# A change to a kernel

A Trainium2 kernel in raw Bass. Each change is traced through the code before it is run; then its result is given, and at the end why.

## The inputs

From the reference program:

~~~python
kernel_name = 'mk_vit_tower_postln_d1_tok_img2048_r4_b4a069'
~~~

The reference program's inputs, by name, type and shape:

~~~text
x: float32 [8, 256, 64, 2]
L0_tok_log_dt: float32 [256]
L0_tok_log_w_real: float32 [256, 64]
L0_tok_w_imag: float32 [256, 64]
L0_attn_w_qkv: float32 [1536, 512]
L0_attn_wo: float32 [512, 512]
L0_attn_lambda_q1: float32 [32]
L0_attn_lambda_q2: float32 [32]
L0_attn_lambda_k1: float32 [32]
L0_attn_lambda_k2: float32 [32]
L0_attn_gamma: float32 [512]
L0_attn_beta: float32 [512]
L0_ffn_gate_w: float32 [64, 512]
L0_ffn_gu_w: float32 [64, 256, 512]
L0_ffn_dp_w: float32 [64, 512, 128]
L0_ffn_sh_gate_w: float32 [128, 512]
L0_ffn_sh_up_w: float32 [128, 512]
L0_ffn_sh_down_w: float32 [512, 128]
L0_ffn_sh_gate1_w: float32 [1, 512]
~~~

## The kernel

This version passes the check below. Parts that the changes do not touch are left out, as marked.

~~~python
import concourse.bass as bass
from concourse import mybir
from contextlib import ExitStack
import math
import numpy as np
F32 = mybir.dt.float32
F32R = mybir.dt.float32r
BF16 = mybir.dt.bfloat16
I32 = mybir.dt.int32
U32 = mybir.dt.uint32
ACT = mybir.ActivationFunctionType
ALU = mybir.AluOpType
AX = mybir.AxisListType
P = 128
BATCH, SEQ, MODES, LEN = 8, 256, 64, 512
TOK = BATCH * SEQ
TILES = TOK // P
FCH = LEN // P
FINE = 64
COARSE = LEN // FINE
ROUND = 1.5 * 2.0 ** 23
TURN = 6.2831845
INV_TURN = 1.0 / (2.0 * math.pi)
CONST = {}
def const_table():
    parts = {}
# ... lines 27 to 35 left out
    for name, f in (("q", scaler), ("k", np.float32(1))):
        c = np.concatenate([cos, cos], 1) * f
        s = np.concatenate([-sin, sin], 1) * f
        for u in range(2):
# ... lines 40 to 46 stand in the diff
    parts["phase_v"] = (0.25 - 0.25 * half)[:, None]
    parts["phase_a"] = (0.25 + 0.25 * half)[:, None]
    parts["phase_b"] = (0.50 + 0.25 * half)[:, None]
    parts["minus_half"] = np.full((P, 1), -0.5)
# ... lines 51 to 57 left out
class Steps:
    def __init__(self, sem):
        self.sem, self.start, self.n = sem, 0, 0
# ... lines 61 to 64 left out
    def wait(self, engine, n=None):
        engine.wait_ge(self.sem, self.start + (self.n if n is None else n))
def bc(ap, axis, n):
    a = ap.unsqueeze(axis)
    shape = list(a.shape)
    shape[axis] = n
    return a.to_broadcast(shape)
def tok_phase(nc, w_qkv, wq, wq_loaded, c_in, log_dt, lwr, wim, consts_in, consts, hT):
    HB = 16
    NB = SEQ // HB
    with ExitStack() as ctx:
        sb = lambda n, s, d=F32: ctx.enter_context(nc.sbuf_tensor("a_" + n, s, d))
        sem = lambda n: ctx.enter_context(nc.semaphore("a_" + n))
# ... lines 78 to 80 left out
        dt, ew, dr, di, ti, e, th, rs, rc, s_, c_, qr, qi, tmp = [sm[:, i, :] for i in range(14)]
        tmpb, w2, wi2, er, ei = ldt[:], lw[:], tmp, th, dt
        U = sb("U", [P, 4, SEQ, COARSE])
        mag, ta, tb, work = [U[:, i] for i in range(4)]
        A, B = sb("A", [P, SEQ, COARSE]), sb("B", [P, SEQ, COARSE])
        EV = sb("EV", [P, SEQ, FINE])
        tT, t2, kk, V = [U[:, i].rearrange("p (t h x) a -> p t h (x a)", t=2, h=HB) for i in range(4)]
# ... lines 88 to 92 left out
        angle, phased, rounded, residue, sine = sem("angle"), sem("phased"), sem("rounded"), sem("residue"), sem("sine")
        v_ready, g2_ready, g_ready, products, evac = sem("v"), sem("g2"), sem("g"), sem("products"), sem("evac")
        exps_in, exps = sem("exps_in"), sem("exps")
        g1_free, b_steps = sem("g1"), sem("coarse_b")
        cst = lambda n: consts[:, CONST[n][0]:CONST[n][0] + CONST[n][1]]
        EB = 32
        with nc.Block() as block:
            @block.sync
            def _(sp):
                sp.dma_start(ldt[:], log_dt.partition_broadcast(P)).then_inc(loaded, 16)
                halves = (slice(0, P // 2), slice(P // 2, P))
                for half in halves:
                    sp.dma_start(lw[half, :], lwr).then_inc(loaded, 16)
                    sp.dma_start(wi[half, :], wim).then_inc(loaded, 16)
                sp.dma_start(consts[:], consts_in).then_inc(loaded, 16)
                for half in halves:
                    for r in range(2):
                        sp.dma_start(C[half, r], c_in[r]).then_inc(c_loaded, 16)
                loads_weights(sp, w_qkv, wq, 0).then_inc(wq_loaded, 16)
            @block.gpsimd
            def _(pool):
# ... lines 114 to 120 stand in the diff
                nc.gpsimd.tensor_tensor(bt, ta, bc(qi, 2, COARSE), ALU.mult).then_inc(b_steps, 1)
                pool.wait_ge(b_steps, 2)
                nc.gpsimd.tensor_tensor(B[:], B[:], bt, ALU.subtract).then_inc(b_steps, 1)
# ... lines 124 to 126 left out
                with nc.gpsimd.Fori(0, NB // 2) as i:
                    for par in range(2):
# ... lines 129 to 135 stand in the diff
            def _(dve):
                st = Steps(dve_s)
                V_ = nc.vector
                def do(ins, wait=True):
                    st.inc(ins)
                    if wait:
                        st.wait(dve)
# ... lines 143 to 192 left out
                dve.wait_ge(exps, SEQ // EB)
                with V_.Fori(0, NB // 2) as i:
                    for par in range(2):
                        n = i * 2 + par
                        hs = bass.ds(n * HB, HB)
                        dve.wait_ge(rounded, n + 1)
                        V_.scalar_tensor_tensor(kk[:, par], kk[:, par], ROUND, t2[:, par], ALU.subtract, ALU.subtract).then_inc(residue, 1)
                        dve.wait_ge(products, n)
                        V_.tensor_tensor(G[:, par], bc(C[:, 0, hs], 2, COARSE), bc(A[:, hs], 3, BATCH), ALU.mult).then_inc(g1_free, 1)
# ... lines 202 to 205 left out
                        V_.tensor_tensor(V[:, par], kk[:, par], EV[:, hs], ALU.mult).then_inc(v_ready, 1)
            @block.scalar
            def _(act):
# ... lines 209 to 213 left out
                A_.activation(e, dr, ACT.Exp, scale=-1.0).then_inc(act_s, 1)
# ... lines 215 to 252 left out
            def _(pe):
                pe.sem_inc(products, 1)
                pe.sem_inc(evac, 1)
                with nc.tensor.Fori(0, NB // 2) as i:
                    for par in range(2):
                        n = i * 2 + par
                        pe.wait_ge(g_ready, n + 2)
                        pe.wait_ge(v_ready, n + 2)
                        pe.wait_ge(evac, n)
                        for h in range(HB):
                            for odd in range(2):
                                ins = nc.tensor.matmul(ps[64 * odd:64 * odd + 64, par, h], V[:, par, h],
                                                       G[:, par, h].rearrange("p (j o) c -> p o j c", o=2)[:, odd],
                                                       start=True, stop=True)
                        ins.then_inc(products, 1)
# ... lines 268 to 270 left out
def attention_phase(nc, hT, y, wq, wq_loaded, w_qkv, lambdas, consts):
    UN = 2 * HEADS
    with ExitStack() as ctx:
        sb = lambda n, s, d=F32: ctx.enter_context(nc.sbuf_tensor("b_" + n, s, d))
        sem = lambda n: ctx.enter_context(nc.semaphore("b_" + n))
        pb = lambda n, s: ctx.enter_context(nc.psum_tensor("b_" + n, s, F32))
        cst = lambda n: consts[:, CONST[n][0]:CONST[n][0] + CONST[n][1]]
        W = [wq, sb("wk", [P, FCH, LEN]), sb("wv", [P, FCH, LEN])]
# ... lines 279 to 306 left out
        def walk(engine, slot):
            for j in range(LAG):
                slot(0, 0, j)
            with engine.Fori(0, BATCH // 2 - 1) as i:
                for j in range(LAG, HEAD_PAIRS):
                    slot(i * 2, 0, j)
                for j in range(HEAD_PAIRS):
                    slot(i * 2 + 1, 1, j)
                for j in range(LAG):
                    slot(i * 2 + 2, 0, j)
            for j in range(LAG, HEAD_PAIRS):
                slot(BATCH - 2, 0, j)
            for j in range(HEAD_PAIRS + LAG):
                slot(BATCH - 1, 1, j)
# ... lines 321 to 330 left out
        with nc.Block() as block:
            @block.sync
            def _(sp):
                for x in (1, 2):
                    load = loads_weights(sp, w_qkv, W[x], x)
                    load.then_inc(wkv_loaded[x - 1], 16)
                    if x == 1:
                        for i, l in enumerate(lambdas):
                            sp.dma_start(lam[:, i, :], l.partition_broadcast(P)).then_inc(lam_loaded, 16)
# ... lines 340 to 364 left out
                V_.tensor_copy(maskb[:, 0:P], cst("before")).then_inc(setup, 1)
# ... lines 366 to 498 left out
            def _(pe):
# ... lines 500 to 525 left out
                def scores(m, j, g, par):
# ... lines 527 to 534 left out
                    T_.matmul(out, identb[:], bc(mask, 1, 2), start=False, stop=True, skip_group_check=True).then_inc(s_scores, 1)
                def slot(c, par, j):
                    now, mixed, turned = behind(c, par, j, 0), behind(c, par, j, 2), behind(c, par, j, LAG)
                    begin, mid, end = pieces(PE_PIECES, c, j)
# ... lines 539 to 593 left out
PE_PIECES, DVE_PIECES, ACT_PIECES = {}, {}, {(0, START): [("take",)]}
# ... lines 595 to 608 left out
        put(PE_PIECES, PLAN["turns"][_n][_i], "turn", *divmod(_n, 2), _i)
EXPERTS, TOPK, INTER = 64, 8, 128
# ... lines 611 to 616 stand in the diff
        sem = lambda n: ctx.enter_context(nc.semaphore("c_" + n))
        pb = lambda n, s: ctx.enter_context(nc.psum_tensor("c_" + n, s, F32))
        cst = lambda n: consts[:, CONST[n][0]:CONST[n][0] + CONST[n][1]]
        Wo = sb("Wo", [P, FCH, LEN])
# ... lines 621 to 629 left out
        hs = sb("hs", [P, 2, FCH, P])
        z = sb("z", [P, LEN])
        zT = sb("zT", [P, FCH, P])
        h1 = sb("h1", [P, LEN])
        h1T = sb("h1T", [P, FCH, P])
        bn, mv, rstd = sb("bn", [P, 6]), sb("mv", [P, 2]), sb("rstd", [P, 2])
        top, topi, topf = sb("top", [P, TOPK]), sb("topi", [P, TOPK], U32), sb("topf", [P, TOPK])
        negtop, wsum = sb("negtop", [P, 1]), sb("wsum", [P, 2])
        onehot, picked = sb("onehot", [P, TOPK, EXPERTS]), sb("picked", [P, TOPK, EXPERTS])
# ... lines 639 to 655 stand in the diff
        rooted, h1_kept, h1_turned, h1_taken, joint = (sem(n) for n in ("root", "h1_kept", "h1_turned", "h1_taken", "joint"))
        s_ex, s_w8, counted, i_turned, i_taken, down, ended = (
            sem(n) for n in ("ex", "w8", "counted", "i_turned", "i_taken", "down", "ended"))
        h1_stored, listed = [sem("h1_stored0"), sem("h1_stored1")], [sem("listed0"), sem("listed1")]
        passed, passed_p, passed_s = sem("passed"), sem("passed_pool"), sem("passed_sync")
        LOADS = 16 * 3
        FIRST, LAST, RAMP = -1, TILES + 2, 5
        def walk(engine, step):
            turns = (TILES - 2 - (FIRST + RAMP)) // 2
            for c in range(FIRST, FIRST + RAMP):
                step(0, c)
            with engine.Fori(0, turns) as i:
                for c in (FIRST + RAMP, FIRST + RAMP + 1):
                    step(i * 2, c)
            for c in range(FIRST + RAMP + 2 * turns, LAST + 1):
                step(0, c)
        def tile(base, c, off):
            n = c + off
            if isinstance(base, int) and not 0 <= n < TILES:
                return None
            return base + n, n % 2, (not isinstance(base, int)) or n >= 2
        with nc.Block() as block:
            @block.sync
            def _(sp):
                sp.dma_start(Wo[:], d["wo"].rearrange("(j p) n -> p j n", p=P)).then_inc(loaded, 16)
                for i, n in enumerate(("gamma", "beta")):
                    for u in range(2):
# ... lines 683 to 694 stand in the diff
                    if late:
                        sp.wait_ge(h1_stored[par], (n - par) * 8)
                    sp.dma_start(h1_out[:, bass.ds(n, 1)], y[:, bass.ds(n, 1)]).then_inc(h1_stored[par], 16)
                store(0, 0, False)
                store(1, 1, False)
                with nc.sync.Fori(1, TILES // 2) as i:
                    for par in range(2):
# ... lines 702 to 711 stand in the diff
                def step(base, c):
                    if t := tile(base, c, 0):
                        n, _, _ = t
                        pool.wait_ge(s_ln, n * LN + 3)
                        nc.gpsimd.tensor_tensor(rstd[:, 1:2], rstd[:, 0:1], cst("minus_half"), ALU.pow).then_inc(rooted, 1)
                    if t := tile(base, c, -2):
                        n, par, _ = t
                        pool.wait_ge(s_rk, n * RK + RK)
                        pool.sem_inc(passed_p, 1)
# ... lines 721 to 727 stand in the diff
            @block.vector
            def _(dve):
                V_ = nc.vector
                st = Steps(setup)
                def do(s, ins, wait=True, alone=False):
                    s.inc(ins)
                    if wait:
                        s.wait(dve)
                    if alone:
                        dve.sem_inc(passed, 1)
                do(st, V_.tensor_copy(beforeb[:], cst("before")), False)
# ... lines 739 to 745 stand in the diff
                dve.sem_inc(passed, 1)
                for t in range(TILES):
                    do(st, V_.bn_aggr(tok_mv[:, t], bna[:, t]), False)
                assert st.n == TOKEN_STATS
                st.wait(dve)
# ... lines 751 to 766 left out
                def step(base, c):
                    if t := tile(base, c, -2):
# ... lines 769 to 772 left out
                        dve.sem_inc(passed, 1)
# ... lines 774 to 778 left out
                        do(q, V_.tensor_tensor(onehot[:], bc(cst("experts"), 1, TOPK), bc(topf[:], 2, EXPERTS), ALU.is_equal))
# ... lines 780 to 815 left out
                    if t := tile(base, c, -2):
# ... lines 817 to 819 left out
                        kept = lambda x: x[:, bass.ds(n * TOPK, TOPK)]
                        dve.wait_ge(counted, n + 1)
                        do(q, V_.tensor_tensor(R[:], pC[:, 0:EXPERTS], carry, ALU.add))
# ... lines 823 to 833 stand in the diff
                        assert q.n == RK
                        V_.tensor_scalar(kept(rw), kept(rw), wsum[:, 1:2], None, ALU.mult)
                    if t := tile(base, c, 0):
# ... lines 837 to 851 left out
            def _(act):
                A_ = nc.scalar
                def residual(n, par, late):
                    if late:
                        act.wait_ge(joined, n - 1)
                    A_.activation(hs[:, par], hT[:, :, bass.ds(n * P, P)], ACT.Copy).then_inc(hs_taken, 1)
                def step(base, c):
                    first = isinstance(base, int)
                    if t := tile(base, c, -1):
# ... lines 861 to 864 left out
                        A_.activation(h1[:], y[:, bass.ds(n, 1)].rearrange("p o n -> p (o n)"), ACT.Copy).then_inc(h1_kept, 1)
                    if t := tile(base, c, -2):
# ... lines 867 to 874 left out
                        A_.activation(rw[:, bass.ds(n * TOPK, TOPK)], top[:], ACT.Exp, bias=negtop[:], accum_out=wsum[:, 0:1]).then_inc(s_w8, 1)
# ... lines 876 to 882 left out
                    if t := tile(base, c, -1):
# ... lines 884 to 887 left out
                        A_.activation(h1T[:].rearrange("p j n -> p (j n)"), pX[:], ACT.Copy).then_inc(h1_taken, 1)
# ... lines 889 to 896 left out
            def _(pe):
# ... lines 898 to 900 left out
                T_.matmul(pC[:, 0:2 * TILES], cst("group"), tok_mv[:].rearrange("p t a -> p (t a)"), start=True, stop=True).then_inc(group, 1)
                pe.wait_ge(setup, SPREAD)
                T_.matmul(pC[:, 0:TILES], cst("group"), diff[:], start=True, stop=True).then_inc(group, 1)
                pe.wait_ge(loaded, LOADS)
                def step(base, c):
                    first = isinstance(base, int)
# ... lines 907 to 933 left out
                    if t := tile(base, c, -2):
# ... lines 935 to 939 left out
                        T_.matmul(pC[:, EXPERTS:2 * EXPERTS], onesb[:], chosen[:], start=True, stop=True).then_inc(counted, 1)
# ... lines 941 to 958 left out
                walk(T_, step)
TOKEN_STATS = 3 + 3 * TILES
# ... lines 961 to 972 stand in the diff
    with ExitStack() as ctx:
        sb = lambda n, s, dt=F32: ctx.enter_context(nc.sbuf_tensor("d_" + n, s, dt))
        sem = lambda n: ctx.enter_context(nc.semaphore("d_" + n))
# ... lines 976 to 990 stand in the diff
        X = sb("X", [P, RING, LEN])
        XT = sb("XT", [P, 2, LEN])
# ... lines 993 to 1000 stand in the diff
        st_s = sem("setup")
        listg, turned, ready = [sem("list_rows0"), sem("list_rows1")], sem("rows_turned"), sem("tables")
        wl = [sem(f"weights{u}") for u in range(RING)]
        xl = [sem(f"gathered{u}") for u in range(RING)]
# ... lines 1005 to 1020 stand in the diff
        with nc.Block() as block:
            @block.vector
            def _(dve):
                V_ = nc.vector
                st = Steps(st_s)
                def do(ins, wait=True):
                    st.inc(ins)
                    if wait:
                        st.wait(dve)
                do(V_.tensor_scalar(nt[:], keep["counts"], 1.0 / P, (P - 1.0) / (2 * P), ALU.mult, ALU.add))
# ... lines 1031 to 1034 left out
                while s < EXPERTS:
                    do(V_.tensor_copy(cum[:, 1 - a, 0:s], cum[:, a, 0:s]), False)
# ... lines 1037 to 1044 stand in the diff
                for g in range(2):
                    do(V_.tensor_scalar(behind[:, g], incl, tt[:, g:g + 1], None, ALU.is_le), False)
                st.wait(dve)
                do(V_.tensor_tensor(picked[:, 0], behind[:], bc(nt[:], 1, 2), ALU.mult), False)
                do(V_.tensor_tensor(picked[:, 1], behind[:], bc(used[:], 1, 2), ALU.mult), False)
                do(V_.tensor_reduce(et[:], behind[:], AX.X, ALU.add))
                do(V_.tensor_reduce(bt[:], picked[:, 0], AX.X, ALU.add), False)
                do(V_.tensor_reduce(ring[:], picked[:, 1], AX.X, ALU.add), False)
                do(V_.tensor_scalar(et[:], et[:], float(EXPERTS - 1), None, ALU.min))
                do(V_.tensor_tensor(new[:], tt[:], bt[:], ALU.is_equal), False)
                do(V_.tensor_tensor(tt[:], tt[:], bt[:], ALU.subtract), False)
                do(V_.tensor_scalar(ringf[:], ring[:], 1.0 / RING, -HALF, ALU.mult, ALU.add))
                do(V_.scalar_tensor_tensor(rowf[:], et[:], float(TOK // P), tt[:], ALU.mult, ALU.add), False)
                do(V_.tensor_scalar(ringf[:], ringf[:], ROUND, ROUND, ALU.add, ALU.subtract))
                do(V_.tensor_scalar(rowi[:], rowf[:], float(EXPERTS * TOK // P - 1), None, ALU.min), False)
                do(V_.scalar_tensor_tensor(ring[:], ringf[:], -float(RING), ring[:], ALU.mult, ALU.add))
                assert st.n == ROWS, st.n
                do(V_.tensor_scalar(livef[:, 0:1], incl[0:1, EXPERTS - 1:], 1.0 / RING, -1.0 / RING - HALF, ALU.mult, ALU.add))
                do(V_.tensor_scalar(livef[:, 1:2], livef[:, 0:1], ROUND, ROUND, ALU.add, ALU.subtract))
                do(V_.tensor_copy(live[:], livef[:, 1:2]), False)
                dve.wait_ge(turned, 1)
                for i, bank in enumerate(table_banks):
                    do(V_.tensor_copy(tab[:, i], bank), False)
                for g in range(2):
# ... lines 1069 to 1075 stand in the diff
                    dve.wait_ge(s_ex, t + 1)
                    if not (isinstance(t, int) and t < 2):
# ... lines 1078 to 1085 left out
                def out(t, u, late=True):
                    dve.wait_ge(dn, t + (1 + RING))
# ... lines 1088 to 1113 stand in the diff
            def _(pool):
                G_ = nc.gpsimd
                pool.wait_ge(st_s, ROWS)
                rows_view = d["lists"].rearrange("(r n) a -> r (n a)", n=P)
                for g in range(2):
                    G_.indirect_dma_start(rows[:, g], None, rows_view,
                                          bass.IndirectOffsetOnAxis(ap=rowi[:, g:g + 1], axis=0)).then_inc(listg[g], 16)
# ... lines 1121 to 1140 stand in the diff
                turn_of(SURE, 0)
                with G_.Fori(SURE // 2, TURNS // 2) as i:
                    with G_.If(i * 2 < end + 1):
# ... lines 1144 to 1155 stand in the diff
                        e = sp.value_load(tab[0:1, 0, bass.ds(t, 1)], min_val=0, max_val=EXPERTS - 1)
                        new = sp.value_load(tab[0:1, 1, bass.ds(t, 1)], min_val=0, max_val=1)
                        at = sp.value_load(tab[0:1, 2, bass.ds(t, 1)], min_val=0, max_val=RING - 1)
                        if not head:
# ... lines 1160 to 1178 stand in the diff
                def x_evac(t, u):
                    act.wait_ge(xt, t + 1)
                    A_.activation(XT[:, u % 2], pX[:, u % 2], ACT.Copy).then_inc(xte, 1)
# ... lines 1182 to 1188 left out
                def turn_of(i, head=False):
                    for u in range(RING):
                        t = i * RING + u
                        x_evac(t + 1, (u + 1) % RING)
                        exps(t, u)
                        if not (head and u == 0):
                            i_evac(t - 1, (u - 1) % RING)
                act.wait_ge(ready, 1)
                end = last_turn(act)
# ... lines 1198 to 1202 left out
            def _(pe):
                T_ = nc.tensor
                pe.wait_ge(st_s, ROWS)
# ... lines 1206 to 1209 left out
                for g in range(2):
                    pe.wait_ge(st_s, ROWS + 7 + g)
                    T_.transpose(pX[:, 0, g * P:(g + 1) * P], rowsf[:, g], ident).then_inc(turned, 1)
                pe.wait_ge(ready, 1)
                pe.sem_inc(dn, RING)
                def x_turn(t, u):
                    pe.wait_ge(xl[u], ((t - u) * PER + 16))
# ... lines 1217 to 1220 left out
                    ins.then_inc(xt, 1)
# ... lines 1222 to 1235 left out
                def down(t, u, at):
                    pe.wait_ge(ite, t + 1)
                    if not (isinstance(t, int) and t < 2):
                        pe.wait_ge(yr, t - 1)
                    T_.matmul(pY[:, u % 2], interT[:, u % 2],
                              W[:, bass.ds(at, 1), FCH * 2 * INTER:WCOLS].rearrange("p o n -> p (o n)"), start=True, stop=True).then_inc(dn, 1)
                def place(t):
                    return pe.value_load(tab[0:1, 2, bass.ds(t, 1)], min_val=0, max_val=RING - 1)
                def turn_of(i, head=False):
                    for u in range(RING):
                        t = i * RING + u
                        x_turn(t + 1, (u + 1) % RING)
                        gate_up(t, u, place(t))
                        if not (head and u < 2):
                            down(t - 2, (u - 2) % RING, place(t - 2))
                        if not (head and u == 0):
                            i_turn(t - 1, (u - 1) % RING)
                end = last_turn(pe)
                x_turn(0, 0)
                turn_of(0, head=True)
                walk(T_, turn_of, end)
                for u in (RING - 2, RING - 1):
                    t = end * RING + u
# ... lines 1259 to 1306 stand in the diff
                    if wait:
                        st.wait(dve)
# ... lines 1309 to 1316 stand in the diff
                    V_.tensor_copy(sta[:, par, 5:6], acc[:, par, 0:1]).then_inc(used, 1)
                    do(V_.bn_stats(bn[:], acc[:, par]))
                    dve.sem_inc(passed_v, 1)
                    do(V_.bn_aggr(sta[:, par, 0:2], bn[:]))
                    do(V_.tensor_scalar(sta[:, par, 2:3], sta[:, par, 1:2], EPS, None, ALU.add))
                    do(V_.reciprocal(sta[:, par, 3:4], sta[:, par, 2:3]))
                    dve.wait_ge(root, n + 1)
                    do(V_.scalar_tensor_tensor(sta[:, par, 5:6], sta[:, par, 0:1], -1.0, sta[:, par, 4:5], ALU.mult, ALU.mult), False)
                    assert st.n == PE_
# ... lines 1326 to 1331 left out
            def _(act):
                def tile(n, par, head):
                    act.wait_ge(sv, n * PE_ + (TOPK + 5))
                    nc.scalar.activation(sta[:, par, 4:5], sta[:, par, 3:4], ACT.Sqrt).then_inc(root, 1)
                    act.wait_ge(sv, n * PE_ + PE_)
                    if not head:
                        act.wait_ge(stored[par], (n - par) * 8)
                    nc.scalar.activation(o[:, par], acc[:, par], ACT.Identity, bias=sta[:, par, 5:6], scale=sta[:, par, 4:5]).then_inc(outr, 1)
                tile(0, 0, True)
                tile(1, 1, True)
                with nc.scalar.Fori(1, TILES // 2) as i:
                    tile(i * 2, 0, False)
                    tile(i * 2 + 1, 1, False)
# ... lines 1345 to 1355 stand in the diff
    with ExitStack() as ctx:
# ... lines 1357 to 1364 stand in the diff
        tok_phase(nc, d["w_qkv"], wq, wq_loaded, d["c"], d["log_dt"], d["log_w_real"], d["w_imag"], d["consts"], consts_sb, hT)
        y = ctx.enter_context(nc.sbuf_tensor("y", [P, TILES, LEN], F32))
# ... lines 1367 to 1396 left out
~~~

## The check

Each version is built for the chip and then run in the instruction-level simulator with its race detector on. The run must end, and the outputs must be finite and agree with the reference within bounds. A version can fail by a data race, a semaphore race, a deadlock, NaN or inf, wrong values, a read of memory that it has not written, or a refusal by the build. The simulator fills memory that was never written with NaN and refuses most reads of bytes that still belong to an earlier tile.

## Change 1, to the kernel above

~~~diff
--- before.py
+++ after.py
@@ -40,7 +40,8 @@
             parts[f"cos_{name}{u}"] = c[u * P:(u + 1) * P]
             parts[f"sin_{name}{u}"] = s[u * P:(u + 1) * P]
     row = lambda v: np.broadcast_to(np.asarray(v, np.float64), (P, len(v)))
-    parts["fine"] = row(np.arange(FINE))
+    parts["count"] = row(np.arange(P))
+    parts["choice"] = p[:, None] * 8 + np.arange(8)[None, :]
     parts["coarse"] = row(np.arange(COARSE) * FINE)
     parts["experts"] = row(np.arange(64))
     half = (p >= 64) * 1.0
@@ -114,7 +115,7 @@
                 pool.wait_ge(dve_s, 3)
                 for i in range(SEQ // EB):
                     hs = slice(i * EB, (i + 1) * EB)
-                    nc.gpsimd.tensor_tensor(EV[:, hs], bc(dr[:, hs], 2, FINE), bc(cst("fine"), 1, EB), ALU.mult).then_inc(exps_in, 1)
+                    nc.gpsimd.tensor_tensor(EV[:, hs], bc(dr[:, hs], 2, FINE), bc(cst("count")[:, 0:FINE], 1, EB), ALU.mult).then_inc(exps_in, 1)
                 bt = G2[:].rearrange("p t h a c -> p (t h a c)").rearrange("p (s a) -> p s a", a=COARSE)
                 pool.wait_ge(dve_s, SCALED)
                 nc.gpsimd.tensor_tensor(B[:], tb, bc(qr, 2, COARSE), ALU.mult).then_inc(b_steps, 1)
@@ -129,7 +130,7 @@
                         n = i * 2 + par
                         hs = bass.ds(n * HB, HB)
                         pool.wait_ge(phased, n + 1)
-                        nc.gpsimd.tensor_tensor(tT[:, par], bc(di[:, hs], 2, FINE), bc(cst("fine"), 1, HB), ALU.mult).then_inc(angle, 1)
+                        nc.gpsimd.tensor_tensor(tT[:, par], bc(di[:, hs], 2, FINE), bc(cst("count")[:, 0:FINE], 1, HB), ALU.mult).then_inc(angle, 1)
                         pool.wait_ge(g_ready, n + 1)
                         nc.gpsimd.tensor_tensor(G2[:, par], bc(C[:, 1, hs], 2, COARSE), bc(B[:, hs], 3, BATCH), ALU.mult).then_inc(g2_ready, 1)
             @block.vector
@@ -611,6 +612,7 @@
 EPS = 1e-5
 UP, GATE, GATE1 = 64, 192, 320
 JOINT = 321
+SPARE = 128
 def mix_phase(nc, hT, y, keep, d, consts):
     with ExitStack() as ctx:
         sb = lambda n, s, dt=F32: ctx.enter_context(nc.sbuf_tensor("c_" + n, s, dt))
@@ -639,17 +641,18 @@
         chosen = sb("chosen", [P, EXPERTS], BF16)
         R = sb("R", [P, EXPERTS])
         posf, pos = sb("posf", [P, TOPK]), sb("pos", [P, 2, TOPK], I32)
-        tok = sb("tok", [P, TILES], I32)
-        tokc = sb("tokc", [P, 2, 1], I32)
+        entry = sb("entry", [P, TILES * TOPK], I32)
+        entryc = sb("entryc", [P, 2, TOPK], I32)
         ex, rc, inter = sb("ex", [P, INTER + 1]), sb("rc", [P, 2, INTER + 1]), sb("inter", [P, INTER])
         interT = sb("interT", [P, INTER])
         beforeb, onesb = sb("beforeb", [P, P], BF16), sb("onesb", [P, P], BF16)
-        zero = sb("zero", [P, EXPERTS * TOK // P], I32)
+        empty = sb("empty", [P, EXPERTS * TOK // P], I32)
+        pad = sb("pad", [SPARE // TOPK, LEN])
         pA = pb("pA", [P, 2, LEN])
         pZ, pX, pR, pC, pI, pD = (pb(n, [P, LEN]) for n in ("pZ", "pX", "pR", "pC", "pI", "pD"))
-        rw, ranks, experts, carry = keep["rw"], keep["ranks"], keep["experts"], keep["counts"]
+        rw, carry = keep["rw"], keep["counts"]
         loaded, gb_loaded, setup, group, grooted = sem("loaded"), sem("gb_loaded"), sem("setup"), sem("group"), sem("group_rstd")
-        zeroed, listed0, spared = sem("zeroed"), sem("list_zero"), sem("spare_zero")
+        emptied, listed0, padded = sem("emptied"), sem("list_empty"), sem("padded")
         s_z, s_ln, s_rt, s_si, s_rk = (sem("dve_" + n) for n in ("z", "norm", "route", "silu", "rank"))
         Z, LN, RT, SI, RK = 2, 4, 6, 4, 7
         z_turned, z_taken, hs_taken, joined = sem("z_turned"), sem("z_taken"), sem("hs_taken"), sem("wo")
@@ -683,12 +686,10 @@
                         sp.dma_start(gb[:, i, u], d[n].rearrange("(u p a) -> u p a", p=P, a=2)[u]).then_inc(gb_loaded, 16)
                 sp.dma_start(Wj[:], d["w_joint"].rearrange("(j p) n -> p j n", p=P)).then_inc(loaded, 16)
                 sp.dma_start(Wd[:], d["sh_down"]).then_inc(loaded, 16)
-                sp.wait_ge(zeroed, 1)
-                sp.dma_start(d["lists"].rearrange("(p n) a -> p (n a)", p=P), zero[:]).then_inc(listed0, 16)
-                sp.wait_ge(listed0, 16)
-                spare = d["slots"].rearrange("(t p) n -> p t n", p=P)[:, TOK * TOPK // P:]
-                sp.dma_start(spare, bc(zero[:, 0:LEN].bitcast(F32), 1, EXPERTS)).then_inc(spared, 16)
-                h1_out = d["h1"].rearrange("(t p) n -> p t n", p=P)
+                sp.wait_ge(emptied, 2)
+                sp.dma_start(d["lists"].rearrange("(p n) a -> p (n a)", p=P), empty[:]).then_inc(listed0, 16)
+                sp.dma_start(d["h1"][TOK:, :], pad[:]).then_inc(padded, 16)
+                h1_out = d["h1"][0:TOK, :].rearrange("(t p) n -> p t n", p=P)
                 def store(n, par, late):
                     sp.wait_ge(s_ln, n * LN + LN)
                     sp.sem_inc(passed_s, 1)
@@ -702,10 +703,12 @@
                         store(i * 2 + par, par, True)
                 for par in range(2):
                     sp.wait_ge(h1_stored[par], 16 * TILES // 2)
-                sp.wait_ge(spared, 16)
+                sp.wait_ge(padded, 16)
             @block.gpsimd
             def _(pool):
-                nc.gpsimd.memset(zero[:], 0).then_inc(zeroed, 1)
+                nc.gpsimd.tensor_scalar(empty[:].rearrange("p (t s) -> p t s", s=P), bc(cst("count"), 1, EXPERTS * TOK // P // P),
+                                        float(TOK * TOPK), None, ALU.add).then_inc(emptied, 1)
+                nc.gpsimd.memset(pad[:], 0).then_inc(emptied, 1)
                 pool.wait_ge(setup, GVAR)
                 nc.gpsimd.tensor_tensor(grstd[:], gvar[:], cst("minus_half").to_broadcast([P, TILES]), ALU.pow).then_inc(grooted, 1)
                 pool.wait_ge(listed0, 16)
@@ -721,7 +724,7 @@
                         for k in range(TOPK):
                             nc.gpsimd.indirect_dma_start(
                                 d["lists"], bass.IndirectOffsetOnAxis(ap=pos[:, par, k:k + 1], axis=0),
-                                tokc[:, par], None).then_inc(listed[par], 16)
+                                entryc[:, par, k:k + 1], None).then_inc(listed[par], 16)
                 walk(nc.gpsimd, step)
                 for par in range(2):
                     pool.wait_ge(listed[par], 16 * TOPK * TILES // 2)
@@ -739,7 +742,7 @@
                 do(st, V_.tensor_copy(onesb[:], cst("ones")), False)
                 do(st, V_.memset(carry, 0.0), False)
                 for t in range(TILES):
-                    do(st, V_.tensor_scalar(tok[:, t:t + 1], cst("lane"), float(P * t), None, ALU.add), False)
+                    do(st, V_.tensor_scalar(entry[:, t * TOPK:(t + 1) * TOPK], cst("choice"), float(P * TOPK * t), None, ALU.add), False)
                 for t in range(TILES):
                     do(st, V_.bn_stats(bna[:, t], y[:, t]), False)
                 st.wait(dve)
@@ -823,11 +826,9 @@
                         do(q, V_.tensor_tensor(carry, pC[:, EXPERTS:2 * EXPERTS], carry, ALU.add), False)
                         do(q, V_.tensor_tensor(picked[:], onehot[:], bc(R[:], 1, TOPK), ALU.mult))
                         do(q, V_.tensor_reduce(posf[:], picked[:], AX.X, ALU.add))
-                        V_.tensor_copy(kept(ranks), posf[:])
-                        V_.tensor_copy(kept(experts), topf[:])
                         if late:
                             dve.wait_ge(listed[par], (n - par) * 8 * TOPK)
-                        do(q, V_.tensor_copy(tokc[:, par], tok[:, bass.ds(n, 1)]), False)
+                        do(q, V_.tensor_copy(entryc[:, par], kept(entry)), False)
                         dve.wait_ge(s_w8, n + 1)
                         do(q, V_.reciprocal(wsum[:, 1:2], wsum[:, 0:1]), False)
                         do(q, V_.scalar_tensor_tensor(pos[:, par], topf[:], float(TOK), posf[:], ALU.mult, ALU.add))
@@ -961,12 +962,10 @@
 SPREAD, GVAR = TOKEN_STATS + 4, TOKEN_STATS + 5
 def keeps(nc, ctx):
     sb = lambda n, s, dt=F32: ctx.enter_context(nc.sbuf_tensor("k_" + n, s, dt))
-    return dict(rw=sb("rw", [P, TILES * TOPK])[:], ranks=sb("ranks", [P, TILES * TOPK])[:],
-                experts=sb("experts", [P, TILES * TOPK])[:], slots=sb("slots", [P, TILES * TOPK])[:], counts=sb("counts", [P, EXPERTS])[:])
+    return dict(rw=sb("rw", [P, TILES * TOPK])[:], counts=sb("counts", [P, EXPERTS])[:])
 MAX_TILES = TOK * TOPK // P + EXPERTS
 RING = 8
-PAIRS = TILES * TOPK
-EACH = PAIRS // (TOK * TOPK // P // RING)
+LAG_STORE = 12
 WCOLS = FCH * 2 * INTER + LEN
 def expert_phase(nc, keep, d, consts):
     NT = MAX_TILES
@@ -976,15 +975,15 @@
         pb = lambda n, s: ctx.enter_context(nc.psum_tensor("d_" + n, s, F32))
         cst = lambda n: consts[:, CONST[n][0]:CONST[n][0] + CONST[n][1]]
         ident = cst("ident")
-        nt, cum, first, used = sb("nt", [P, EXPERTS]), sb("cum", [P, 2, EXPERTS]), sb("first", [P, EXPERTS]), sb("used", [P, EXPERTS])
+        nt, cum, used = sb("nt", [P, EXPERTS]), sb("cum", [P, 2, EXPERTS]), sb("used", [P, EXPERTS])
         behind, picked = sb("behind", [P, 2, EXPERTS]), sb("picked", [P, 2, 2, EXPERTS])
         et, bt, tt, new, ring, ringf = (sb(n, [P, 2]) for n in ("et", "bt", "tt", "new", "ring", "ringf"))
         rowf = sb("rowf", [P, 2])
         rowi = sb("rowi", [P, 2], I32)
         rows = sb("rows", [P, 2, P], I32)
         rowsf = sb("rowsf", [P, 2, P])
-        idx = sb("idx", [P, 2 * P], I32)
-        idxc = sb("idxc", [P, 2, RING], I32)
+        dest, source, sourcef = sb("dest", [P, 2 * P], I32), sb("source", [P, 2 * P], I32), sb("sourcef", [P, 2 * P])
+        destc, sourcec = sb("destc", [P, 2, RING], I32), sb("sourcec", [P, 2, RING], I32)
         livef, live = sb("livef", [1, 2]), sb("live", [1, 1], I32)
         tab = sb("tab", [1, 3, 2 * P], I32)
         W = sb("W", [P, RING, WCOLS])
@@ -993,8 +992,6 @@
         ex, inter = sb("ex", [P, INTER]), sb("inter", [P, 2, INTER])
         interT = sb("interT", [P, 2, INTER])
         Y = sb("Y", [P, RING, LEN])
-        oneh = sb("oneh", [P, EACH, EXPERTS])
-        base = sb("base", [P, EACH])
         pX, pG, pY = pb("pX", [P, 2, LEN]), pb("pG", [P, 2, LEN]), pb("pY", [P, 2, LEN])
         pI = pb("pI", [P, LEN])
         table_banks = [b[0:1, n, 0:2 * P] for b, n in ((pG, 0), (pG, 1), (pY, 0))]
@@ -1005,16 +1002,15 @@
         yl = [sem(f"stored{u}") for u in range(RING)]
         xt, xte, gu, s_ex, s_r, s_in = sem("xt"), sem("xt_evac"), sem("gate_up"), sem("ex"), sem("rc"), sem("inter")
         it, ite, dn, yr = sem("it"), sem("it_evac"), sem("down"), sem("y_ready")
-        idxs, passed, s_pos = sem("idx_copied"), sem("passed"), sem("positions")
-        passed_sp = sem("passed_sync")
+        sources, dests, passed = sem("sources_copied"), sem("dests_copied"), sem("passed")
         PER = 16 // RING
         HALF = (RING - 1.0) / (2 * RING)
         SURE, TURNS = TOK * TOPK // P // RING, NT // RING
         def last_turn(engine):
             return engine.value_load(live[0:1, 0:1], min_val=SURE - 1, max_val=TURNS - 1)
-        def walk(engine, turn_of, end, sure=None):
+        def walk(engine, turn_of, end):
             with engine.Fori(1, SURE) as i:
-                (sure or turn_of)(i)
+                turn_of(i)
             with engine.Fori(SURE, TURNS) as i:
                 with engine.If(i < end + 1):
                     turn_of(i)
@@ -1037,8 +1033,6 @@
                     do(V_.tensor_tensor(cum[:, 1 - a, s:], cum[:, a, s:], cum[:, a, 0:EXPERTS - s], ALU.add))
                     a, s = 1 - a, 2 * s
                 incl = cum[:, a]
-                do(V_.tensor_tensor(first[:], incl, nt[:], ALU.subtract))
-                do(V_.tensor_scalar(first[:], first[:], float(P), None, ALU.mult))
                 for g in range(2):
                     do(V_.tensor_scalar(tt[:, g:g + 1], cst("lane"), float(P * g), None, ALU.add), False)
                 st.wait(dve)
@@ -1069,7 +1063,9 @@
                     dve.wait_ge(listg[g], 16)
                     do(V_.tensor_copy(rowsf[:, g], rows[:, g]))
                 dve.wait_ge(turned, 3)
-                do(V_.tensor_copy(idx[:], pX[:, 0, 0:2 * P]))
+                do(V_.tensor_copy(dest[:], pX[:, 0, 0:2 * P]), False)
+                do(V_.tensor_scalar(sourcef[:], pX[:, 0, 0:2 * P], 1.0 / TOPK, -(TOPK - 1.0) / (2 * TOPK), ALU.mult, ALU.add))
+                do(V_.tensor_scalar(source[:], sourcef[:], ROUND, ROUND, ALU.add, ALU.subtract))
                 V_.tensor_copy(tt[:, 0:1], tt[:, 1:2]).then_inc(ready, 1)
                 def silu(t, u):
                     w = u % 2
@@ -1088,26 +1084,15 @@
                     if late:
                         dve.wait_ge(yl[u], (t - u) * PER)
                     V_.tensor_copy(Y[:, u], pY[:, u % 2]).then_inc(yr, 1)
-                def place(i):
-                    pairs = bass.ds(i * EACH, EACH)
-                    V_.tensor_tensor(oneh[:], bc(cst("experts"), 1, EACH), bc(keep["experts"][:, pairs], 2, EXPERTS), ALU.is_equal).then_inc(s_pos, 1)
-                    dve.wait_ge(s_pos, i * 4 + 1)
-                    V_.tensor_tensor(oneh[:], oneh[:], bc(first[:], 1, EACH), ALU.mult).then_inc(s_pos, 1)
-                    dve.wait_ge(s_pos, i * 4 + 2)
-                    V_.tensor_reduce(base[:], oneh[:], AX.X, ALU.add).then_inc(s_pos, 1)
-                    dve.wait_ge(s_pos, i * 4 + 3)
-                    V_.tensor_tensor(keep["slots"][:, pairs], keep["ranks"][:, pairs], base[:], ALU.add).then_inc(s_pos, 1)
-                def turn_of(i, head=False, placing=False):
+                def turn_of(i, head=False):
                     for u in range(RING):
                         t = i * RING + u
                         silu(t, u)
                         if not (head and u < 2):
                             out(t - 2, (u - 2) % RING, late=not head)
-                        if placing and u == RING // 2:
-                            place(i)
                 end = last_turn(dve)
-                turn_of(0, True, placing=True)
-                walk(V_, turn_of, end, lambda i: turn_of(i, placing=True))
+                turn_of(0, True)
+                walk(V_, turn_of, end)
                 for u in (RING - 2, RING - 1):
                     out(end * RING + u, u)
             @block.gpsimd
@@ -1121,20 +1106,32 @@
                 for g in range(2):
                     pool.wait_ge(listg[g], 16)
                 pool.wait_ge(ready, 1)
-                def turn_of(i, par, head=False):
-                    G_.tensor_copy(idxc[:, par], idx[:, bass.ds(i * RING, RING)]).then_inc(idxs, 1)
-                    pool.wait_ge(idxs, i + 1)
+                def gather(t, u, par, head=False):
+                    if not head:
+                        pool.wait_ge(xt, t - (RING - 1))
+                        pool.sem_inc(passed, 1)
+                    G_.indirect_dma_start(X[:, u], None, d["h1"],
+                                          bass.IndirectOffsetOnAxis(ap=sourcec[:, par, u:u + 1], axis=0)).then_inc(xl[u], 16)
+                def scatter(t, u, par):
+                    pool.wait_ge(yr, t + 1)
+                    pool.sem_inc(passed, 1)
+                    b = (u - LAG_STORE) % RING
+                    G_.indirect_dma_start(d["choices"], bass.IndirectOffsetOnAxis(ap=destc[:, par, u:u + 1], axis=0),
+                                          Y[:, b], None, bounds_check=TOK * TOPK - 1, oob_is_err=False).then_inc(yl[b], 16)
+                def turn_of(i, par, first=0):
+                    G_.tensor_copy(sourcec[:, par], source[:, bass.ds(i * RING, RING)]).then_inc(sources, 1)
+                    pool.wait_ge(sources, i + 1)
+                    if first < RING:
+                        G_.tensor_copy(destc[:, par, first:], dest[:, bass.ds(i * RING + (first - LAG_STORE), RING - first)]).then_inc(dests, 1)
+                        pool.wait_ge(dests, i)
                     pool.sem_inc(passed, 1)
                     for u in range(RING):
-                        t = i * RING + u
-                        if not head:
-                            pool.wait_ge(xt, t - (RING - 1))
-                            pool.sem_inc(passed, 1)
-                        G_.indirect_dma_start(X[:, u], None, d["h1"],
-                                              bass.IndirectOffsetOnAxis(ap=idxc[:, par, u:u + 1], axis=0)).then_inc(xl[u], 16)
+                        gather(i * RING + u, u, par, head=isinstance(i, int) and i == 0)
+                        if u >= first:
+                            scatter(i * RING + (u - LAG_STORE), u, par)
                 end = last_turn(pool)
-                turn_of(0, 0, True)
-                turn_of(1, 1)
+                turn_of(0, 0, first=RING)
+                turn_of(1, 1, first=LAG_STORE - RING)
                 with G_.Fori(1, SURE // 2) as i:
                     turn_of(i * 2, 0)
                     turn_of(i * 2 + 1, 1)
@@ -1144,12 +1141,21 @@
                         turn_of(i * 2 + 1, 1)
                     with G_.If(i * 2 < end):
                         turn_of(i * 2 + 2, 0)
+                rest = 2 * RING - LAG_STORE
                 for u in range(RING):
                     pool.wait_ge(xl[u], end * 16 + 32)
+                    pool.sem_inc(passed, 1)
+                G_.tensor_copy(destc[:, 0, 0:rest], dest[:, bass.ds(end * RING + (RING - rest), rest)]).then_inc(dests, 1)
+                pool.wait_ge(dests, end + 2)
+                pool.sem_inc(passed, 1)
+                for u in range(rest):
+                    scatter(end * RING + (RING - rest + u), u, 0)
+                for u in range(RING):
+                    pool.wait_ge(yl[u], end * 16 + 16)
+                    pool.sem_inc(passed, 1)
             @block.sync
             def _(sp):
                 sp.wait_ge(ready, 1)
-                yv = d["slots"].rearrange("(t p) n -> p t n", p=P)
                 def turn_of(i, head=False):
                     for u in range(RING):
                         t = i * RING + u
@@ -1160,19 +1166,9 @@
                             sp.wait_ge(dn, t + 1)
                         sp.dma_start(W[:, bass.ds(at, 1)].rearrange("p o n -> p (o n)"),
                                      d["w_experts"][bass.ds(e, 1)].rearrange("o p n -> p (o n)"), cond=new).then_inc(wl[u], 16)
-                        if not head:
-                            store(t - RING, u)
-                def store(t, u):
-                    sp.wait_ge(yr, t + 1)
-                    sp.dma_start(yv[:, bass.ds(t, 1)].rearrange("p o n -> p (o n)"), Y[:, u]).then_inc(yl[u], 16)
                 end = last_turn(sp)
                 turn_of(0, True)
                 walk(nc.sync, turn_of, end)
-                for u in range(RING):
-                    store(end * RING + u, u)
-                for u in range(RING):
-                    sp.wait_ge(yl[u], end * 16 + 16)
-                    sp.sem_inc(passed_sp, 1)
             @block.scalar
             def _(act):
                 A_ = nc.scalar
@@ -1259,48 +1255,26 @@
                     if u == RING - 1:
                         i_turn(t, u)
                     down(t, u, place(t))
-ROWS = 4 + 12 + 2 + 4 + 13
+ROWS = 4 + 12 + 4 + 13
 def combine_phase(nc, y, keep, d, out, consts):
     with ExitStack() as ctx:
         sb = lambda n, s, dt=F32: ctx.enter_context(nc.sbuf_tensor("e_" + n, s, dt))
         sem = lambda n: ctx.enter_context(nc.semaphore("e_" + n))
         Gt = sb("G", [P, 2, TOPK, LEN])
-        posi = sb("posi", [P, TILES * TOPK], I32)
-        posc = sb("posc", [P, 2, TOPK], I32)
         rwc = sb("rwc", [P, 2, TOPK])
         acc = sb("acc", [P, 2, LEN])
         o = sb("o", [P, 2, LEN])
         bn, sta = sb("bn", [P, 6]), sb("sta", [P, 2, 6])
-        s_posi, s_posc, passed, passed_v = sem("posi"), sem("posc"), sem("passed"), sem("passed_v")
-        got = [sem(f"got{i}") for i in range(2 * TOPK)]
+        passed_v = sem("passed")
+        got = [sem("got0"), sem("got1")]
         sv, root, outr = sem("steps"), sem("root"), sem("out_ready")
         stored = [sem("stored0"), sem("stored1")]
         used = sem("used")
         PE_ = TOPK + 6
         with nc.Block() as block:
-            @block.gpsimd
-            def _(pool):
-                G_ = nc.gpsimd
-                pool.wait_ge(s_posi, 1)
-                def tile(n, par, head):
-                    if not head:
-                        pool.wait_ge(used, n - 1)
-                        pool.sem_inc(passed, 1)
-                    G_.tensor_copy(posc[:, par], posi[:, bass.ds(n * TOPK, TOPK)]).then_inc(s_posc, 1)
-                    pool.wait_ge(s_posc, n + 1)
-                    pool.sem_inc(passed, 1)
-                    for k in range(TOPK):
-                        G_.indirect_dma_start(Gt[:, par, k], None, d["slots"],
-                                              bass.IndirectOffsetOnAxis(ap=posc[:, par, k:k + 1], axis=0)).then_inc(got[par * TOPK + k], 16)
-                tile(0, 0, True)
-                tile(1, 1, True)
-                with G_.Fori(1, TILES // 2) as i:
-                    tile(i * 2, 0, False)
-                    tile(i * 2 + 1, 1, False)
             @block.vector
             def _(dve):
                 V_ = nc.vector
-                V_.tensor_copy(posi[:], keep["slots"][:, 0:TILES * TOPK]).then_inc(s_posi, 1)
                 st = Steps(sv)
                 def do(ins, wait=True):
                     st.inc(ins)
@@ -1309,8 +1283,8 @@
                 def tile(n, par, head):
                     st.start, st.n = n * PE_, 0
                     do(V_.tensor_copy(rwc[:, par], keep["rw"][:, bass.ds(n * TOPK, TOPK)]))
+                    dve.wait_ge(got[par], (n - par) * 8 + 16)
                     for k in range(TOPK):
-                        dve.wait_ge(got[par * TOPK + k], (n - par) * 8 + 16)
                         before = y[:, bass.ds(n, 1)].rearrange("p o n -> p (o n)") if k == 0 else acc[:, par]
                         do(V_.scalar_tensor_tensor(acc[:, par], Gt[:, par, k], rwc[:, par, k:k + 1], before,
                                                    ALU.mult, ALU.add))
@@ -1345,11 +1319,22 @@
             @block.sync
             def _(sp):
                 ov = out.rearrange("b (u p) n -> p (b u) n", p=P)
-                with nc.sync.Fori(0, TILES // 2) as i:
+                choices = d["choices"].rearrange("(t p k) n -> p t k n", p=P, k=TOPK)
+                def load(n, par):
+                    sp.dma_start(Gt[:, par], choices[:, bass.ds(n, 1)].rearrange("p o k n -> p (o k) n")).then_inc(got[par], 16)
+                def store(n, par):
+                    sp.wait_ge(outr, n + 1)
+                    sp.dma_start(ov[:, bass.ds(n, 1)].rearrange("p o n -> p (o n)"), o[:, par]).then_inc(stored[par], 16)
+                load(0, 0)
+                load(1, 1)
+                with nc.sync.Fori(0, TILES // 2 - 1) as i:
                     for par in range(2):
                         n = i * 2 + par
-                        sp.wait_ge(outr, n + 1)
-                        sp.dma_start(ov[:, bass.ds(n, 1)].rearrange("p o n -> p (o n)"), o[:, par]).then_inc(stored[par], 16)
+                        sp.wait_ge(used, n + 1)
+                        load(n + 2, par)
+                        store(n, par)
+                for par in range(2):
+                    store(TILES - 2 + par, par)
                 for par in range(2):
                     sp.wait_ge(stored[par], 16 * TILES // 2)
 def build(nc, d, out):
@@ -1357,8 +1342,8 @@
         consts_sb = ctx.enter_context(nc.sbuf_tensor("consts_sb", [P, d["consts"].shape[1]], F32))
         keep = keeps(nc, ctx)
         d["lists"] = nc.dram_tensor("lists", (EXPERTS * TOK, 1), I32, kind="Internal").ap()
-        d["h1"] = nc.dram_tensor("h1", (TOK, LEN), F32, kind="Internal").ap()
-        d["slots"] = nc.dram_tensor("slots", (MAX_TILES * P, LEN), F32, kind="Internal").ap()
+        d["h1"] = nc.dram_tensor("h1", (TOK + SPARE // TOPK, LEN), F32, kind="Internal").ap()
+        d["choices"] = nc.dram_tensor("choices", (TOK * TOPK, LEN), F32, kind="Internal").ap()
         hT = ctx.enter_context(nc.sbuf_tensor("hT", [P, FCH, TOK], F32))
         wq = ctx.enter_context(nc.sbuf_tensor("wq", [P, FCH, LEN], F32))
         wq_loaded = ctx.enter_context(nc.semaphore("wq_loaded"))
~~~

### Trace

1. The hunks, in order.
 - Constants: `fine` becomes `count` (128 wide), and `choice` = 8p+k is added.
 - Token phase: two Pool reads now use `cst("count")[:, 0:FINE]`.
 - Mix phase: `tok`/`tokc`/`zero` become `entry` [P,128], `entryc` [P,2,8] and `empty` [P,1024]. `pad` [16,512] is new. Semaphores `emptied` and `padded` are new. The stores of `ranks`/`experts` go.
 - Keeps: three buffers are dropped, and `LAG_STORE = 12`.
 - Expert phase: `first`, `oneh`, `base` and `place(i)` go. `dest`, `source`, `sourcef`, `destc` and `sourcec` come. Pool now scatters Y into `choices`, and sync stores no longer exist.
 - `ROWS` loses 2. The combine phase loads by plain DMA with two `got` semaphores. In `build`, h1 has 2064 rows and `choices` has 16384.

2. Constants. `row(np.arange(P))` is [128,128], and its first 64 columns equal the old `fine`. `p` is one-dimensional, since `half` made from it takes `[:, None]`, so `choice` is [128,8]. This closes.

3. List fill. `EXPERTS * TOK // P // P` = 8, so `empty` is viewed as [P,8,128], each block 16384+s. Row p of the list starts at 1024p, a multiple of 128, so list slot f holds 16384 + f mod 128. Pool increments `emptied` twice, and sync waits for 2 before both DMAs. Pool waits `listed0` 16 before scattering. `pad` goes to h1 rows 2048..2063, disjoint from `d["h1"][0:TOK, :]`, and `padded` is waited for at the end. Written before read.

4. Is `entryc` reused too early? DVE waits `listed[par]` at (n-par)*64. Tile n has (n-par)/2 predecessors of its parity at 128 each, which is the same number. The `do(q, ...)` calls are still R, carry, picked, posf, entryc, reciprocal and pos: 7 = RK. `TOKEN_STATS` still counts one instruction per tile for `entry`. Closed.

5. Space. Mix gains 448+56+2048 bytes plus 288 for constants and loses 1536, so about 1.3 KB. The total cannot be formed. Expert and combine phases shrink.

6. Setup counts. Two waited steps on `first` are removed, and `ROWS` drops from 35 to 33. PE's `ROWS + 7 + g` still follows 3 live steps and 3 table copies. `dest` is issued unwaited, but the wait after `sourcef` counts both, so both pX reads end before `ready`. `source` is round(m + r/8 - 7/16), with offset within ±0.4375, giving m. The largest is 16511//8 = 2063, inside h1.

7. Pool's first turns. Turn 0 has first=8: gathers only. Turn 1 has first=4: `destc[:,1,4:]` takes dest[0:4], `dests` reaches 1, and the scatters at u=4..7 are tiles 0..3 from Y slots (u-12)%8 = 0..3. Turn 2 takes dest[4:12], for tiles 4..11. `pool.wait_ge(dests, i)` matches.

8. Can Pool and DVE deadlock? `out(t)` needs the store of tile t-8, which Pool issues after gather t+4. That gather needs xt ≥ t-3, already met when PE reaches `down(t)`. No cycle.

9. Is `destc[:, par]` overwritten while turn i-2's scatters still use it? Those are tiles 8i-28..8i-21. Turn i-1 ended after a wait for yr ≥ 8i-12, so DVE had passed `dve.wait_ge(yl[u], (t - u) * PER)` for tile 8i-13, which covers tile 8i-21. The rest are covered likewise. Steady state is ordered. `sourcec` is covered through xt.

10. The tail. Pool runs through turn end+1, whose scatters are tiles 8·end-4..8·end+3. The remaining four are 8·end+4..8·end+7, slots 4..7, and `dests` reaches end+2. The counts are right. But the copy goes to `destc[:, 0, 0:rest]`. With end odd, say 19, turn 20 used parity 0, and tiles 148..151 read `destc[:,0,0:4]`. Before the tail copy Pool has waited for yr ≥ 156 and for gathers on `xl`. `out(155)` covers the store of tile 147 only. Tile 148's store is awaited by `out(156)`, which Pool has not waited for. The Trainium skill's DMA page says DMAs are not ordered across the 16 engines and offers the completion semaphore as the ordering, and `yl` is not waited for here. With end odd this overwrites the indices of scatters whose `yl` count is not waited for, a doubt if an offset read lasts until completion. With end even (turn end, tiles up to 8·end-5) it is ordered.

11. Which tiles does the last turn carry? `live` is floor((incl-1)/8), so up to 7 tiles lie beyond the total. For tile j = total, `behind` counts 64, `et` is clamped to 63, `tt` becomes 0, and the row is 63*16 + 0: expert 63's first list row again. Formerly such a tile went to a slot nobody read. Now its indices are real entries, and it scatters to the same `choices` rows. `new` is 1 there, so weights 63 are loaded again and the values are equal: no wrong numbers.

12. Are these two scatters ordered? With expert 63 holding about 2 tiles, the first is tile total-2 and the repeat is tile total. The repeat waits for yr ≥ total+1, and `out(total)` waits for the store of total-8 only. Nothing awaits the store of total-2. Two DRAM writes to the same rows can be unordered unless total is a multiple of 8 or expert 63 has none or at least 8 tiles. How far the race detector resolves indirect addresses is not shown. The list scatters of the mix phase run unordered to distinct rows, so it does not take the whole tensor.

13. Ending and combine. `yl[u]` reaches 16(end+1), and Pool waits for `end * 16 + 16`. All 16384 choices are written once or twice before the block ends, and empty lanes fall to the bounds check. Combine: `load(n + 2, par)` follows used ≥ n+1, and `got` is waited for at 8(n-par)+16, one load in flight per semaphore. The view `(t p k)` matches token*8+k. Closed.

14. Weighing. Arithmetic, counts, indices and steady-state reuse close. Two pairs remain in doubt, both near the end of the expert phase: the repeated scatter of expert 63's rows, and the tail overwrite of `destc[:, 0]` when end is odd. Both depend on routing, and each on how the detector views indirect DMAs. Values should stay right, so if the version fails, a data race is the expected form.

Verdict before the run: it fails with a data race (chance of passing: 45 in 100).

### Result

The version failed with a data race.

~~~text
RaceCondition: Single-core race (core 0)
WRITE(choices) without proper synchronization with prior op WRITE(choices) that updates d_stored4 to 320, but this WRITE only waited on d_stored4 >= 304. Both are SDMA packets (numbered per (queue, engine) ring, over the whole run, in the order their producers registered them): prior is packet #454 on SWDGE queue 0 (qPoolDynamic) engine 0; current is packet #457 on SWDGE queue 0 (qPoolDynamic) engine 0: same ring (engine 0), but no packet from #454 up to (not including) #457 carries DMB or WB, and a bit on the later packet itself orders nothing before it. Remedy: DMB or WB on the earlier packe [cut]
Prior Instruction I-8363 :  PL DMACopy out=[dt.float32@choices_set:[[512, 16384], [1, 512]]] in=[dt.float32@d_Y_set+2048:[[4096, 128], [1, 512]], dt.int32@d_destc_set:[[16, 128], [1, 1]], R[Pool_val_16383_8361]] queue=qPoolDynamic mode=Copy oob_is_err=False cce_op=AluOpType.bypass single_packet=False ant_dge_precooked=False  update:S[d_stored4]+=16
Current Instruction I-8384 :  PL DMACopy out=[dt.float32@choices_set:[[512, 16384], [1, 512]]] in=[dt.float32@d_Y_set+3584:[[4096, 128], [1, 512]], dt.int32@d_destc_set+3:[[16, 128], [1, 1]], R[Pool_val_16383_8382]] queue=qPoolDynamic mode=Copy oob_is_err=False cce_op=AluOpType.bypass single_packet=False ant_dge_precooked=False  update:S[d_stored7]+=16
~~~

## Trying a fix

Steps 11 and 12 found it. In the message, prior I-8363 takes `d_stored4` to 320, tile 156; current I-8384 on `d_stored7`, `destc+3`, is tile 159; the 304 is the wait in `out(156)`. The remedy text is cut. The repair supplies dead tiles an always-empty list row.

~~~diff
--- before.py
+++ after.py
@@ -688,5 +688,6 @@
                 sp.dma_start(Wd[:], d["sh_down"]).then_inc(loaded, 16)
                 sp.wait_ge(emptied, 2)
-                sp.dma_start(d["lists"].rearrange("(p n) a -> p (n a)", p=P), empty[:]).then_inc(listed0, 16)
+                sp.dma_start(d["lists"][0:EXPERTS * TOK, :].rearrange("(p n) a -> p (n a)", p=P), empty[:]).then_inc(listed0, 16)
+                sp.dma_start(d["lists"][EXPERTS * TOK:, :].rearrange("(p n) a -> p (n a)", p=1), empty[0:1, 0:P]).then_inc(listed0, 16)
                 sp.dma_start(d["h1"][TOK:, :], pad[:]).then_inc(padded, 16)
                 h1_out = d["h1"][0:TOK, :].rearrange("(t p) n -> p t n", p=P)
@@ -712,5 +713,5 @@
                 pool.wait_ge(setup, GVAR)
                 nc.gpsimd.tensor_tensor(grstd[:], gvar[:], cst("minus_half").to_broadcast([P, TILES]), ALU.pow).then_inc(grooted, 1)
-                pool.wait_ge(listed0, 16)
+                pool.wait_ge(listed0, 32)
                 def step(base, c):
                     if t := tile(base, c, 0):
@@ -1044,6 +1045,5 @@
                 do(V_.tensor_reduce(et[:], behind[:], AX.X, ALU.add))
                 do(V_.tensor_reduce(bt[:], picked[:, 0], AX.X, ALU.add), False)
-                do(V_.tensor_reduce(ring[:], picked[:, 1], AX.X, ALU.add), False)
-                do(V_.tensor_scalar(et[:], et[:], float(EXPERTS - 1), None, ALU.min))
+                do(V_.tensor_reduce(ring[:], picked[:, 1], AX.X, ALU.add))
                 do(V_.tensor_tensor(new[:], tt[:], bt[:], ALU.is_equal), False)
                 do(V_.tensor_tensor(tt[:], tt[:], bt[:], ALU.subtract), False)
@@ -1051,5 +1051,6 @@
                 do(V_.scalar_tensor_tensor(rowf[:], et[:], float(TOK // P), tt[:], ALU.mult, ALU.add), False)
                 do(V_.tensor_scalar(ringf[:], ringf[:], ROUND, ROUND, ALU.add, ALU.subtract))
-                do(V_.tensor_scalar(rowi[:], rowf[:], float(EXPERTS * TOK // P - 1), None, ALU.min), False)
+                do(V_.tensor_scalar(et[:], et[:], float(EXPERTS - 1), None, ALU.min), False)
+                do(V_.tensor_scalar(rowi[:], rowf[:], float(EXPERTS * TOK // P), None, ALU.min), False)
                 do(V_.scalar_tensor_tensor(ring[:], ringf[:], -float(RING), ring[:], ALU.mult, ALU.add))
                 assert st.n == ROWS, st.n
@@ -1342,5 +1343,5 @@
         consts_sb = ctx.enter_context(nc.sbuf_tensor("consts_sb", [P, d["consts"].shape[1]], F32))
         keep = keeps(nc, ctx)
-        d["lists"] = nc.dram_tensor("lists", (EXPERTS * TOK, 1), I32, kind="Internal").ap()
+        d["lists"] = nc.dram_tensor("lists", (EXPERTS * TOK + P, 1), I32, kind="Internal").ap()
         d["h1"] = nc.dram_tensor("h1", (TOK + SPARE // TOPK, LEN), F32, kind="Internal").ap()
         d["choices"] = nc.dram_tensor("choices", (TOK * TOPK, LEN), F32, kind="Internal").ap()
~~~

`rowf` now uses the unclamped 64, so every tile past the total reads list row 1024, which holds only values from 16384 up, and the bounds check drops its writes. `et` is still clamped before `ROWS`, which stays 33. Pool waits for both fills. No SBUF is added. The remaining risks are a scatter with every index out of bounds, and the `destc` overwrite of step 10, which this message does not name. Chance of passing: 82 in 100.

The patched version passed the check.

The run confirms that the repeated rows were the fault, and a scatter whose indices are all out of bounds is accepted. The patch cures it: surplus tiles write nothing, at the price of 128 more list entries and one more fill for Pool to wait for. On a chip it was not run. The tail copy into `destc[:, 0, 0:rest]` is unchanged; a wait on `yl[4]` to `yl[7]` for `end * 16` before it would close step 10's doubt.

## Why change 1 failed

Within one ring a write after an earlier write is not ordered; the Trainium skill's DMA page offers only the completion semaphore, and no wait between the two scatters covered the completion of the first. The old kernel stored tile t at slot t, so no two stores overlapped.

By the printed code both writers carry the same rows and weights, so a chip would likely hold the same bytes in either order (not run; the `used` lines are left out).

The trace in hindsight. The forecast was right. Steps 11 and 12 decided it, and they hold: the clamp to 63, the repeated rows, and an `out(total)` wait that reaches only total-8.

Step 12's doubt about indirect addresses is largely settled: the detector named this pair, while the patched version keeps many overlapping scatters to distinct rows.

Step 10's second suspicion, the tail copy into `destc[:, 0, 0:rest]`, is not what was reported. Here end is 19, odd, the case that step 10 feared, and the patched version keeps those lines. So the checker accepts them on these inputs. That pass settles nothing for a chip.

To carry over. When a store by tile position becomes a scatter by list index, follow the surplus tiles past the real total: a clamp that once chose harmless work may now name rows another scatter in flight is writing.
